# A change to a kernel

A Trainium2 kernel in raw Bass. Each change is traced through the code before it is run; then its result is given, and at the end why.

## The inputs

From the reference program:

~~~python
kernel_name = 'mk_adj_preln_d4_adj_r2_7f5823'
~~~

The reference program's inputs, by name, type and shape:

~~~text
x: float32 [4096, 128]
adj: float32 [4096, 4096]
L0_gnn_weight: float32 [128, 128]
L0_gnn_bias: float32 [128]
L1_gnn_beta: float32 [1]
L2_gnn_W: float32 [128, 128]
L2_gnn_b: float32 [128]
L3_gnn_kernels: float32 [2, 128, 64]
L3_gnn_att_kernels: float32 [2, 128]
~~~

## The kernel

This version passes the check below. Parts that the changes do not touch are left out, as marked.

~~~python
from contextlib import ExitStack
import concourse.bass as bass
from concourse import mybir
P = 128
F = 128
N = 4096
T = N // P
HEADS = 2
FH = F // HEADS
NB = 512
J = N // NB
GRID = P // HEADS
LN_EPS = 1e-5
COS_EPS = 1e-7
F32_MIN = -3.4028234663852886e38
ALU = mybir.AluOpType
ACT = mybir.ActivationFunctionType
F32 = mybir.dt.float32
BF16 = mybir.dt.bfloat16
FP8 = mybir.dt.float8e4
I32 = mybir.dt.int32
U8 = mybir.dt.uint8
AX_X = mybir.AxisListType.X
RMAX = bass.bass_isa.ReduceOp.max
class Tally:
    def __init__(self, sem):
        self.sem, self.n = sem, 0
    def up(self, ins):
        ins.then_inc(self.sem, 1)
        self.n = self.n + 1
        return ins
    def wait(self, eng):
        eng.wait_ge(self.sem, self.n)
class looped:
    def __init__(self, eng, count, *tallies):
        self.eng, self.count, self.tallies = eng, count, tallies
    def __enter__(self):
        self.cm = self.eng.Fori(0, self.count)
        i = self.cm.__enter__()
        self.base = [t.n for t, _ in self.tallies]
        for (t, per), b in zip(self.tallies, self.base):
            t.n = i * per + b
        return i
    def __exit__(self, *exc):
        r = self.cm.__exit__(*exc)
        for (t, per), b in zip(self.tallies, self.base):
            t.n = b + self.count * per
        return r
def build(nc, x, adj_t, w0, b0, beta, w2t, b2, k3, att, out):
    with ExitStack() as ctx:
        def sb(name, shape, dt):
            return ctx.enter_context(nc.sbuf_tensor(name, shape, dt))
        sems = {}
        def sem(name):
            if name not in sems:
                sems[name] = ctx.enter_context(nc.semaphore(name))
            return sems[name]
        table = nc.dram_tensor("v_table", (N, F), F32).ap()
        deg_dram = nc.dram_tensor("deg_rows", (N,), F32).ap()
        adj8 = sb("adj8", [P, T, N], FP8)
        ONE8 = 56.0
        adj_u8 = adj8[:].bitcast(U8)
        arena = sb("arena", [P, 73984 // 4], F32)
        def view(at, nbytes, dt):
            v = arena[:, at // 4:(at + nbytes) // 4]
            return v if dt == F32 else v.bitcast(dt)
        SPLIT_W = 3 * F + 2
        x0 = view(0, 16384, F32).rearrange("p (i f) -> p i f", f=F)
        ht0 = view(24704, 16384, F32)
        gs = view(0, 24704, BF16).rearrange("p (t c) -> p t c", c=SPLIT_W)
        ring0 = view(41088, 8192, F32).rearrange("p (b c) -> p b c", c=NB)
        STAGES, TQ, NQ = 4, 4, 256
        stage = view(49408, 16384, F32).rearrange("p (s t n) -> p s t n", s=STAGES, n=NQ)
        vring = view(24704, 1024, F32).rearrange("p (b f) -> p b f", b=2)
        xr = view(0, 16384, F32).rearrange("p (i f) -> p i f", f=F)
        ht = view(16384, 16384, F32)
        tp = view(32768, 16384, F32).rearrange("p (t f) -> p t f", f=F)
        dt_ = view(32768, 16384, F32)
        hp = view(32768, 16640, F32).rearrange("p (t c) -> p t c", c=130)
        gs2 = view(32768, 24704, BF16).rearrange("p (t c) -> p t c", c=SPLIT_W)
        vt = view(49408, 16384, F32)
        norm_bc = view(49408, 16384, F32)
        work = view(65792, 8192, F32).rearrange("p (b c) -> p b c", c=NB)
        junk = view(65792, 8192, BF16)[:, 0:2048]
        over_j = sb("over_j", [P, NB], BF16)[:]
        ind = view(49408, 4096, FP8).rearrange("p (t k) -> p t k", k=P)
        rows = view(53504, 12288, F32).rearrange("p (r h n) -> p r h n", r=3, n=NB)
        ident = sb("ident", [P, P], F32)
        ident_bf = sb("ident_bf", [P, P], BF16)
# ... lines 90 to 95 left out
        small = sb("small", [P, 512], F32)
# ... lines 97 to 99 left out
        degs = small[:, 288:320]
        degp = small[:, 320:352]
        none = small[:, 352:384]
        normp = small[:, 384:416]
        misc = small[:, 416:512]
        eps_col = misc[:, 0:1]
        beta_col = misc[:, 1:2]
        nbeta = misc[:, 2:3]
# ... lines 108 to 114 left out
        rinv2 = misc[:, 21:25]
        s_col = misc[:, 25:27]
        tneigh = sb("tneigh", [P, T * HEADS], F32)[:].rearrange("p (t h) -> p t h", h=HEADS)
        column = sb("column", [P, 2, T], BF16)
        grid = sb("grid", [P, GRID], F32)
        over_raw = view(53504, 4096, U8)
        over = view(49408, 4096, U8)
# ... lines 122 to 125 left out
        ps = ctx.enter_context(nc.psum_tensor("ps", [P, 8, NB], F32))
        x_rows = x.rearrange("(i q) f -> q i f", q=P)
        out_rows = out.rearrange("(i q) f -> q i f", q=P)
        adj_spread = adj_t.rearrange("(p t) n -> p t n", p=P)
        def spread(a, t, k=1):
            v = a.rearrange("f (p t) -> f t p", t=T)
            if isinstance(t, int) and k == 1:
                return v[:, t, :]
            return v[:, bass.ds(t, k), :].rearrange("f o p -> f (o p)")
        QB = N // NQ
        QT = T // TQ
        HB = 4 * NB
        block = ctx.enter_context(nc.Block())
        def wait_reg(eng, s, value):
            eng.wait_ge(s, value)
            eng.sem_inc(sem("waits_passed"), 1)
        def tile(a, i):
            return a[:, bass.ds(i, 1), :].rearrange("p o f -> p (o f)")
        def col(a, i):
            return a[:, bass.ds(i, 1)]
        def blk(a, j, w=NB):
            return a[:, bass.ds(j * w, w)]
        @block.sync
        def _(sp):
            sp.dma_start(x0, x_rows).then_inc(sem("x0_in"), 16)
            for dst, src in ((w0s[:], w0), (w2s[:], w2t),
                             (k3s[:, 0:F].rearrange("p (h f) -> p h f", h=HEADS), k3.rearrange("h d f -> d h f")),
                             (b0s[:], b0.partition_broadcast(P)), (b2s[:], b2.partition_broadcast(P)),
                             (beta_col, beta.partition_broadcast(P))):
                sp.dma_start(dst, src).then_inc(sem("w_in"), 16)
            with sp.Fori(0, QB) as b:
                for q in range(QT):
                    sp.wait_ge(sem("cast"), b * QT + q + 1)
                    sp.dma_start(stage[:, q % STAGES], adj_spread[:, q * TQ:(q + 1) * TQ, bass.ds(b * NQ, NQ)]
                                 ).then_inc(sem(f"adj_in{q % STAGES}"), 16)
            sp.wait_ge(sem("agg0"), T)
            sp.dma_start(xr, x_rows).then_inc(sem("xr_in"), 16)
            sp.wait_ge(sem("agg0_used"), 2 + T)
            with nc.allow_non_contiguous_dma(reason="one word per node, once"):
                sp.dma_start(deg_dram.rearrange("(i q) -> q i", q=P), degs).then_inc(sem("deg_out"), 16)
            sp.wait_ge(sem("deg_out"), 16)
            sp.dma_start(degp, deg_dram.rearrange("(p t) -> p t", p=P)).then_inc(sem("deg_in"), 16)
            for u in range(2):
                sp.wait_ge(sem(f"v_stored{u}"), 16 * (T // 2))
            sp.dma_start(tp, table.rearrange("(p t) f -> p t f", p=P)).then_inc(sem("tp_in"), 16)
            sp.wait_ge(sem("x2"), 1)
            sp.dma_start(work[:, 0, 0:HEADS * F], att.rearrange("h f -> (h f)").partition_broadcast(P)
                         ).then_inc(sem("att_in"), 16)
            sp.wait_ge(sem("x3"), 1)
            sp.dma_start(out_rows, xr).then_inc(sem("out_stored"), 16)
            sp.wait_ge(sem("out_stored"), 16)
        def dve_front(dve, c, tag, src, ring):
            c.wait(dve)
            for i in range(T):
                c.up(nc.vector.bn_stats(stats[:, i, :], src[:, i, :]))
            c.wait(dve)
            for i in range(T):
                c.up(nc.vector.bn_aggr(mv[:, i, :], stats[:, i, :]))
            c.wait(dve)
            nc.vector.memset(eps_col, LN_EPS).then_inc(sem("var" + tag), 1)
            dve.wait_ge(sem("std" + tag), 1)
            c.up(nc.vector.reciprocal(rstd, rstd))
            c.wait(dve)
            with dve.Fori(0, J // 2) as g2:
                for u in range(2):
                    dve.wait_ge(sem("yt" + tag), g2 * 2 + u + 1)
                    for k in range(4):
                        i = g2 * 8 + u * 4 + k
                        ins = nc.vector.tensor_scalar(ring[:, u, k * F:(k + 1) * F], tile(src, i),
                                                      tile(mv, i)[:, 0:1], col(rstd, i), ALU.subtract, ALU.mult)
                    ins.then_inc(sem("y" + tag), 1)
        def pe_front(pe, tag, ring):
            pe.sem_inc(sem("yt" + tag), 2)
            with pe.Fori(0, J // 2) as g2:
                for u in range(2):
                    pe.wait_ge(sem("y" + tag), g2 * 2 + u + 1)
                    pe.wait_ge(sem("ht" + tag), g2 * 2 + u + 1)
                    for k in range(4):
                        ins = nc.tensor.transpose(ps[:, u, k * F:(k + 1) * F], ring[:, u, k * F:(k + 1) * F], ident[:])
                    ins.then_inc(sem("yt" + tag), 1)
        def act_front(act, tag, dst):
            act.sem_inc(sem("ht" + tag), 2)
            act.wait_ge(sem("var" + tag), 1)
            nc.scalar.activation(rstd, mv[:, :, 1], ACT.Sqrt, bias=eps_col).then_inc(sem("std" + tag), 1)
            with act.Fori(0, J // 2) as g2:
                for u in range(2):
                    act.wait_ge(sem("yt" + tag), g2 * 2 + u + 3)
                    nc.scalar.activation(blk(dst, g2 * 2 + u), ps[:, u, :], ACT.Relu).then_inc(sem("ht" + tag), 1)
        def pe_features(pe, tag, h, w):
            pe.wait_ge(sem("ht" + tag), 2 + J)
            for g2 in range(J // 2):
                for u in range(2):
                    pe.wait_ge(sem("g_read" + tag), g2 * 2 + u + 1)
                    for k in range(4):
                        ins = nc.tensor.matmul(ps[:, 2 + u, k * F:(k + 1) * F], spread(h, g2 * 8 + u * 4 + k), w,
                                               start=True, stop=True)
                    ins.then_inc(sem("g" + tag), 1)
        def act_features(act, tag, ring, dst):
            with act.Fori(0, J // 2) as g2:
                for u in range(2):
                    act.wait_ge(sem("g_read" + tag), g2 * 2 + u + 3)
                    nc.scalar.activation(dst[:, bass.ds(g2 * 8 + u * 4, 4), 0:F],
                                         ring[:, u].rearrange("p (k f) -> p k f", f=F), ACT.Copy
                                         ).then_inc(sem("part1" + tag), 1)
        def dve_features(dve, c, tag, ring, dst, scale):
# ... lines 231 to 253 left out
            nc.vector.memset(zero_col, 0.0).then_inc(sem("split" + tag), 1)
        def pe_aggregate(pe, i, u, tag, src, width, credit_wait):
            pe.wait_ge(sem("agg" + tag + "_used"), credit_wait)
            for t in range(T):
                ins = nc.tensor.matmul(ps[:, u, 0:width], adj8[:, t, i * P:(i + 1) * P], src[:, t, 0:width],
                                       start=(t == 0), stop=(t == T - 1))
            ins.then_inc(sem("agg" + tag), 1)
        @block.gpsimd
        def _(pool):
            nc.gpsimd.memset(ident[:], 0.0).then_inc(sem("id0"), 1)
            nc.gpsimd.memset(ones[:], 1.0).then_inc(sem("id0"), 1)
            nc.gpsimd.iota(grid[:], [[1, GRID]], base=0, channel_multiplier=0,
                           allow_small_or_imprecise_dtypes=True).then_inc(sem("id0"), 1)
            pool.wait_ge(sem("id0"), 3)
            nc.gpsimd.affine_select(out=ident[:], in_=ident[:], compare_op=ALU.not_equal, fill=1.0, base=0,
                                    pattern=[[-1, P]], channel_multiplier=1).then_inc(sem("ident"), 1)
            with pool.Fori(0, T // 2) as b:
                for u in range(2):
                    pool.wait_ge(sem("v"), b * 2 + u + 1)
                    pool.dma_start(table[bass.ds((b * 2 + u) * P, P), :], vring[:, u, :]
                                   ).then_inc(sem(f"v_stored{u}"), 16)
            pool.wait_ge(sem("norm_bc"), J)
            pool.wait_ge(sem("normp"), 1)
            for j in range(J):
                for t in range(T):
                    pool.wait_ge(sem("pv1"), j * T + t + 1)
                    nc.gpsimd.tensor_scalar(work[:, t % 4, :], norm_bc[:, j * NB:(j + 1) * NB], normp[:, t:t + 1], COS_EPS,
                                            ALU.mult, ALU.add).then_inc(sem("den1"), 1)
            pool.wait_ge(sem("trange"), 1)
            nc.gpsimd.partition_all_reduce(trange[:, 4:8], trange[:, 0:4], P, RMAX).then_inc(sem("trange_all"), 1)
        @block.scalar
        def _(act):
# ... lines 286 to 294 left out
            with act.Fori(0, J // 2) as g2:
                for u in range(2):
                    act.wait_ge(sem("vt_ps"), g2 * 2 + u + 1)
                    nc.scalar.activation(blk(vt, g2 * 2 + u), ps[:, u, :], ACT.Copy).then_inc(sem("vt"), 1)
            act.sem_inc(sem("column"), 2)
            with act.Fori(0, N // 2) as n2:
                for p2 in range(2):
                    act.wait_ge(sem("row_max"), n2 * 2 + p2 + 1)
                    nc.scalar.activation(column[:, p2, :], adj_u8[:, :, bass.ds(n2 * 2 + p2, 1)].rearrange("p t o -> p (t o)"),
                                         ACT.Copy, scale=1.0 / ONE8).then_inc(sem("column"), 1)
            act_front(act, "1", ht)
            act.sem_inc(sem("hp"), 2)
# ... lines 307 to 312 left out
            act.wait_ge(sem("sumsq"), 1)
            nc.scalar.activation(normp, normp, ACT.Sqrt).then_inc(sem("normp"), 1)
            act.sem_inc(sem("sumsq_bc"), 2)
            with act.Fori(0, J // 2) as g2:
                for u in range(2):
                    act.wait_ge(sem("sumsq_bc"), g2 * 2 + u + 1)
                    nc.scalar.activation(work[:, u, :], blk(ht, g2 * 2 + u), ACT.Square).then_inc(sem("sq"), 1)
                    act.wait_ge(sem("sumsq_bc"), g2 * 2 + u + 3)
                    nc.scalar.activation(blk(norm_bc, g2 * 2 + u), ps[:, u, :], ACT.Sqrt).then_inc(sem("norm_bc"), 1)
            nc.scalar.preload_act_table(ACT.Exp)
            act.wait_ge(sem("beta"), 1)
            with act.Fori(0, J) as j:
                with act.Fori(0, T // 4) as tt:
                    for u in range(4):
                        act.wait_ge(sem("cos1"), j * T + tt * 4 + u + 5)
                        nc.scalar.activation(work[:, u, :], work[:, u, :], ACT.Exp, bias=nbeta, scale=beta_col
                                             ).then_inc(sem("exp1"), 1)
            act_front(act, "2", ht)
            act.wait_ge(sem("deg1"), 1)
            nc.scalar.activation(degs, degs, ACT.Sqrt).then_inc(sem("deg_sqrt"), 1)
            nc.scalar.activation(degp, degp, ACT.Sqrt).then_inc(sem("deg_sqrt"), 1)
            act_features(act, "2", work, gs2)
            act_front(act, "3", ht)
# ... lines 336 to 348 left out
            with act.Fori(0, J) as j:
# ... lines 350 to 358 left out
                with act.Fori(0, T // 2) as tt:
                    for u in range(2):
                        g = j * T + tt * 2 + u
                        act.wait_ge(sem("pv3"), g + 1)
                        for h in range(HEADS):
                            nc.scalar.activation(work[:, 2 * u + h, :], rows[:, 0, h, :], ACT.Exp,
                                                 bias=tile(tneigh, tt * 2 + u)[:, h:h + 1]).then_inc(sem("ez3"), 1)
                    for u in range(2):
                        for h in range(HEADS):
                            act.wait_ge(sem("score3"), j * (T * 2) + tt * 4 + u * 2 + h + 1)
                            nc.scalar.activation(work[:, 2 * u + h, :], work[:, 2 * u + h, :], ACT.Exp
                                                 ).then_inc(sem("exp3"), 1)
        @block.tensor
        def _(pe):
            pe.wait_ge(sem("ident"), 1)
            pe_front(pe, "0", ring0)
            pe.wait_ge(sem("w_in"), 16 * 6)
            pe_features(pe, "0", ht0, w0s[:])
            pe.wait_ge(sem("split0"), 1)
            for b in range(QB):
                pe.wait_ge(sem("cast"), b * QT + STAGES + QT)
                for u in range(2):
                    pe_aggregate(pe, b * 2 + u, u, "0", gs, 3 * F + 1, b * 2 + u + 1)
            pe.wait_ge(sem("tp_in"), 16)
            pe.wait_ge(sem("agg0_used"), 2 + T)
            for g2 in range(J // 2):
# ... lines 385 to 387 left out
                        ins = nc.tensor.transpose(ps[:, u, k * P:(k + 1) * P], tile(tp, g2 * 8 + u * 4 + k), ident[:])
                    ins.then_inc(sem("vt_ps"), 1)
            pe.wait_ge(sem("vt"), 2 + J)
            with pe.Fori(0, N // 2) as n2:
              for p2 in range(2):
                n = n2 * 2 + p2
                for half in range(2):
                    if half == 0:
                        pe.wait_ge(sem("column"), n + 3)
                    pe.wait_ge(sem("mask_used"), n * 2 + half + 1)
                    for t in range(T // 2):
                        tt = half * (T // 2) + t
                        ins = nc.tensor.matmul(ps[:, 4 * half + t // 4, (t % 4) * P:(t % 4 + 1) * P],
                                               column[:, p2, tt:tt + 1].to_broadcast([P, P]), ident_bf[:],
                                               start=True, stop=True)
                    ins.then_inc(sem("mask"), 1)
            pe.wait_ge(sem("pooled"), 1)
            for g2 in range(J // 2):
                for u in range(2):
                    pe.wait_ge(sem("x0"), g2 * 2 + u + 1)
                    for k in range(4):
                        ins = nc.tensor.transpose(ps[:, u, k * P:(k + 1) * P], blk(dt_, g2 * 8 + u * 4 + k, P), ident[:])
# ... lines 410 to 420 left out
                    pe.wait_ge(sem("sq"), g2 * 2 + u + 1)
                    nc.tensor.matmul(ps[:, u, :], ones[:], work[:, u, :], start=True, stop=True
                                     ).then_inc(sem("sumsq_bc"), 1)
            pe.wait_ge(sem("norm_bc"), J)
            pe.wait_ge(sem("hp"), 2 + J)
            pe.sem_inc(sem("pv1"), 4)
            def dots(j, t, u, g):
                pe.wait_ge(sem("cos1"), g + 1)
                nc.tensor.matmul(ps[:, u, :], spread(ht, t), blk(ht, j), start=True, stop=True).then_inc(sem("dot1"), 1)
            def weigh(t, u, g, first, last):
                pe.wait_ge(sem("prob1"), g + 1)
                for s in range(4):
                    ins = nc.tensor.matmul(ps[:, 4 + s, 0:F + 1], work[:, u, s * P:(s + 1) * P], tile(hp, t)[:, 0:F + 1],
                                           start=first, stop=last)
                ins.then_inc(sem("pv1"), 1)
            def block1(j, last_block):
                pe.wait_ge(sem("x1b"), j + 1)
                for t in range(T):
                    weigh(t, t % 4, j * T + t, t == 0, t == T - 1)
                    if t + 4 < T:
                        dots(j, t + 4, t % 4, j * T + t + 4)
                    elif not last_block:
                        dots(j + 1, t + 4 - T, t % 4, j * T + t + 4)
# ... lines 444 to 472 left out
                ins.then_inc(sem("cnt"), 1)
            pe.wait_ge(sem("over"), 1)
            pe.sem_inc(sem("pv3"), 2)
            with pe.Fori(0, J) as j:
# ... lines 477 to 479 left out
                pe.wait_ge(sem("over_j"), j + 1)
                for h in range(HEADS):
                    nc.tensor.matmul(ps[:, 3 * (1 - h), :], head_ones[:, h, :], over_j, start=True, stop=True
                                     ).then_inc(sem("steps"), 1)
                def weigh3(tt, first, last):
                    for u in range(2):
                        pe.wait_ge(sem("prob3"), j * (T * 2) + tt * 4 + u * 2 + 2)
                        for s in range(4):
                            for h in range(HEADS):
                                ins = nc.tensor.matmul(ps[:, 4 + s, h * (FH + 1):(h + 1) * (FH + 1)],
                                                       work[:, 2 * u + h, s * P:(s + 1) * P],
                                                       cp[:, bass.ds(tt * 2 + u, 1), h, :].rearrange("p o f -> p (o f)"),
                                                       start=(first and u == 0 and h == 0),
                                                       stop=(last and u == 1 and h == 1), skip_group_check=True)
                        ins.then_inc(sem("pv3"), 1)
# ... lines 495 to 499 left out
        def _(dve):
            c = Tally(sem("dve_chain"))
            c.up(nc.vector.memset(zero_col, 0.0))
            dve.wait_ge(sem("ident"), 1)
            c.up(nc.vector.tensor_copy(ident_bf[:], ident[:]))
            dve.wait_ge(sem("x0_in"), 16)
# ... lines 506 to 509 left out
            def activate0(b, stored):
                for u in range(2):
                    i = b * 2 + u
                    dve.wait_ge(sem("agg0"), i + 1)
                    if stored is not None:
                        dve.wait_ge(sem(f"v_stored{u}"), stored)
                    c.up(nc.vector.tensor_reduce(vring[:, u, :], ps[:, u, 0:3 * F].rearrange("p (s f) -> p f s", s=3),
                                                 AX_X, ALU.add))
                    nc.vector.tensor_copy(col(degs, i), ps[:, u, 3 * F:3 * F + 1]).then_inc(sem("agg0_used"), 1)
                    c.wait(dve)
                    c.up(nc.vector.tensor_tensor(vring[:, u, :], vring[:, u, :], b0s[:], ALU.add))
                    c.wait(dve)
                    nc.vector.tensor_scalar(vring[:, u, :], vring[:, u, :], 0.0, None, ALU.max).then_inc(sem("v"), 1)
            activate0(0, None)
            with looped(dve, T // 2 - 1, (c, 4)) as b:
                activate0(b + 1, b * 16 + 16)
            dve.wait_ge(sem("agg0_used"), 2 + T)
            c.up(nc.vector.tensor_scalar(none, degs, 0.0, F32_MIN, ALU.is_equal, ALU.mult))
            dve.wait_ge(sem("vt"), 2 + J)
            dve.sem_inc(sem("mask_used"), 2)
            dve.sem_inc(sem("row_max"), 2)
            with dve.Fori(0, N) as n:
                for half in range(2):
                    if half:
                        dve.wait_ge(sem("mask_used"), n * 2 + half + 2)
                    wait_reg(dve, sem("mask"), n * 2 + half + 1)
                    nc.vector.tensor_tensor_reduce(junk, vt[:, half * HB:(half + 1) * HB],
                                                   ps[:, 4 * half:4 * half + 4, :].rearrange("p b n -> p (b n)"), 1.0,
                                                   rowmax if half else 0.0, ALU.mult, ALU.max,
                                                   rowmax2 if half else rowmax).then_inc(sem("mask_used"), 1)
                dve.wait_ge(sem("mask_used"), n * 2 + 4)
                nc.vector.tensor_copy(col(dt_, n), rowmax2).then_inc(sem("row_max"), 1)
            dve.wait_ge(sem("row_max"), 2 + N)
            nc.vector.memset(zero_col, 0.0).then_inc(sem("pooled"), 1)
            dve.wait_ge(sem("xr_in"), 16)
            dve.sem_inc(sem("x0"), 2)
            with dve.Fori(0, J // 2) as g2:
                for u in range(2):
                    dve.wait_ge(sem("pooled_ps"), g2 * 2 + u + 1)
                    for k in range(4):
                        i = g2 * 8 + u * 4 + k
                        ins = nc.vector.scalar_tensor_tensor(tile(xr, i), ps[:, u, k * P:(k + 1) * P], col(none, i),
                                                             tile(xr, i), ALU.add, ALU.add)
                    ins.then_inc(sem("x0"), 1)
            dve.wait_ge(sem("x0"), 2 + J)
            dve_front(dve, c, "1", xr, work)
            dve.wait_ge(sem("hp"), 2 + J)
            c.up(nc.vector.memset(hp[:, :, F], 1.0))
# ... lines 558 to 563 left out
            c.up(nc.vector.tensor_scalar(nbeta, beta_col, -1.0, None, ALU.mult))
            c.wait(dve)
            nc.vector.tensor_tensor(nbeta, nbeta, beta_col, ALU.min).then_inc(sem("beta"), 1)
            dve.sem_inc(sem("cos1"), 4)
            dve.sem_inc(sem("x1b"), 1)
            with looped(dve, J, (c, T + 1)) as j:
                with looped(dve, T // 4, (c, 4)) as tt:
                    def cosines(u):
                        g = j * T + tt * 4 + u
                        w = work[:, u, :]
                        dve.wait_ge(sem("den1"), g + 1)
                        c.up(nc.vector.reciprocal(w, w))
                        dve.wait_ge(sem("dot1"), g + 1)
                        c.wait(dve)
                        nc.vector.tensor_tensor(w, w, ps[:, u, :], ALU.mult).then_inc(sem("cos1"), 1)
                    def masked(u):
                        w = work[:, u, :]
                        dve.wait_ge(sem("exp1"), j * T + tt * 4 + u + 1)
                        nc.vector.tensor_tensor(w, w, adj_u8[:, bass.ds(tt * 4 + u, 1), bass.ds(j * NB, NB)].rearrange(
                            "p o n -> p (o n)"), ALU.mult).then_inc(sem("prob1"), 1)
                    cosines(0)
                    cosines(1)
# ... lines 586 to 671 left out
                dve.wait_ge(sem("cnt"), j + 1)
# ... lines 673 to 678 left out
                nc.vector.tensor_copy(over_j, blk(over, j)).then_inc(sem("over_j"), 1)
# ... lines 680 to 730 left out
def kernel(**inputs):
# ... lines 732 to 748 left out
    args = [nc.dram_tensor(n, a.shape, _mybir.dt.from_np(a.dtype), kind="ExternalInput").ap()
            for n, a in arrays.items()]
    out = nc.dram_tensor("out_0", (4096, 128), _mybir.dt.float32, kind="ExternalOutput").ap()
# ... lines 752 to 755 left out
~~~

## The check

Each version is built for the chip and then run in the instruction-level simulator with its race detector on. The run must end, and the outputs must be finite and agree with the reference within bounds. A version can fail by a data race, a semaphore race, a deadlock, NaN or inf, wrong values, a read of memory that it has not written, or a refusal by the build. The simulator fills memory that was never written with NaN and refuses most reads of bytes that still belong to an earlier tile.

## Change 1, to the kernel above

~~~diff
--- before.py
+++ after.py
@@ -10,8 +10,14 @@
 NB = 512
 J = N // NB
 GRID = P // HEADS
+CHUNK = 4
+CHUNKS = T // CHUNK
+KEEP = 32
+KEY0 = 134 * P
+GATHERS = 4
 LN_EPS = 1e-5
 COS_EPS = 1e-7
+TINY = 1e-18
 F32_MIN = -3.4028234663852886e38
 ALU = mybir.AluOpType
 ACT = mybir.ActivationFunctionType
@@ -19,9 +25,11 @@
 BF16 = mybir.dt.bfloat16
 FP8 = mybir.dt.float8e4
 I32 = mybir.dt.int32
+U32 = mybir.dt.uint32
 U8 = mybir.dt.uint8
 AX_X = mybir.AxisListType.X
 RMAX = bass.bass_isa.ReduceOp.max
+RADD = bass.bass_isa.ReduceOp.add
 class Tally:
     def __init__(self, sem):
         self.sem, self.n = sem, 0
@@ -55,7 +63,8 @@
             if name not in sems:
                 sems[name] = ctx.enter_context(nc.semaphore(name))
             return sems[name]
-        table = nc.dram_tensor("v_table", (N, F), F32).ap()
+        list_dram = nc.dram_tensor("dense_rows", (2 * N, 1), I32).ap()
+        table = nc.dram_tensor("v_table", (N + 1, F), F32).ap()
         deg_dram = nc.dram_tensor("deg_rows", (N,), F32).ap()
         adj8 = sb("adj8", [P, T, N], FP8)
         ONE8 = 56.0
@@ -71,6 +80,23 @@
         ring0 = view(41088, 8192, F32).rearrange("p (b c) -> p b c", c=NB)
         STAGES, TQ, NQ = 4, 4, 256
         stage = view(49408, 16384, F32).rearrange("p (s t n) -> p s t n", s=STAGES, n=NQ)
+        key_diag = view(41088, 8192, BF16).rearrange("p (t k) -> p t k", k=P)
+        slots = view(65792, 512, F32).rearrange("p (b k) -> p b k", b=2)
+        keys = view(25728, 4096, F32).rearrange("p (i k) -> p i k", k=KEEP)
+        tmp = [view(b, 4096, I32) for b in (0, 4096)]
+        tri = view(8192, 512, F32)
+        flag = view(8704, 128, F32)
+        cnt = view(8832, 128, F32)
+        seen = view(8960, 128, F32)
+        pos = view(9088, 128, I32)
+        posf = view(9216, 128, F32)
+        ids = view(9344, 128, I32)
+        scan = view(9472, 512, F32).rearrange("p (b w i) -> p b w i", b=2, w=2)
+        tile_max = view(9984, 256, F32).rearrange("p (w i) -> p w i", w=2)
+        rows_list = view(0, 16384, I32)[0:1, :]
+        pooled = view(16384, 16384, F32).rearrange("p (i f) -> p i f", f=F)
+        index = view(65792, 4096, I32).rearrange("p (i k) -> p i k", k=KEEP)
+        gathered = view(69888, 2048, F32).rearrange("p (s f) -> p s f", f=F)
         vring = view(24704, 1024, F32).rearrange("p (b f) -> p b f", b=2)
         xr = view(0, 16384, F32).rearrange("p (i f) -> p i f", f=F)
         ht = view(16384, 16384, F32)
@@ -79,10 +105,9 @@
         hp = view(32768, 16640, F32).rearrange("p (t c) -> p t c", c=130)
         gs2 = view(32768, 24704, BF16).rearrange("p (t c) -> p t c", c=SPLIT_W)
         vt = view(49408, 16384, F32)
-        norm_bc = view(49408, 16384, F32)
+        inv_bc = view(49408, 16384, F32)
         work = view(65792, 8192, F32).rearrange("p (b c) -> p b c", c=NB)
-        junk = view(65792, 8192, BF16)[:, 0:2048]
-        over_j = sb("over_j", [P, NB], BF16)[:]
+        junk = view(71936, 2048, U8)
         ind = view(49408, 4096, FP8).rearrange("p (t k) -> p t k", k=P)
         rows = view(53504, 12288, F32).rearrange("p (r h n) -> p r h n", r=3, n=NB)
         ident = sb("ident", [P, P], F32)
@@ -101,6 +126,7 @@
         degp = small[:, 320:352]
         none = small[:, 352:384]
         normp = small[:, 384:416]
+        neg_eps_inv = normp
         misc = small[:, 416:512]
         eps_col = misc[:, 0:1]
         beta_col = misc[:, 1:2]
@@ -115,7 +141,12 @@
         rinv2 = misc[:, 21:25]
         s_col = misc[:, 25:27]
         tneigh = sb("tneigh", [P, T * HEADS], F32)[:].rearrange("p (t h) -> p t h", h=HEADS)
-        column = sb("column", [P, 2, T], BF16)
+        control = sb("control", [P, 4, T], I32)
+        index_now = sb("index_now", [P, GATHERS], I32)[:]
+        best = view(66304, 128, F32)
+        key_col = misc[:, 28:29]
+        column = view(49152, 64, BF16)
+        over_j = small[:, 0:256].bitcast(BF16)
         grid = sb("grid", [P, GRID], F32)
         over_raw = view(53504, 4096, U8)
         over = view(49408, 4096, U8)
@@ -158,8 +189,6 @@
                     sp.wait_ge(sem("cast"), b * QT + q + 1)
                     sp.dma_start(stage[:, q % STAGES], adj_spread[:, q * TQ:(q + 1) * TQ, bass.ds(b * NQ, NQ)]
                                  ).then_inc(sem(f"adj_in{q % STAGES}"), 16)
-            sp.wait_ge(sem("agg0"), T)
-            sp.dma_start(xr, x_rows).then_inc(sem("xr_in"), 16)
             sp.wait_ge(sem("agg0_used"), 2 + T)
             with nc.allow_non_contiguous_dma(reason="one word per node, once"):
                 sp.dma_start(deg_dram.rearrange("(i q) -> q i", q=P), degs).then_inc(sem("deg_out"), 16)
@@ -167,7 +196,11 @@
             sp.dma_start(degp, deg_dram.rearrange("(p t) -> p t", p=P)).then_inc(sem("deg_in"), 16)
             for u in range(2):
                 sp.wait_ge(sem(f"v_stored{u}"), 16 * (T // 2))
-            sp.dma_start(tp, table.rearrange("(p t) f -> p t f", p=P)).then_inc(sem("tp_in"), 16)
+            sp.dma_start(tp, table[0:N].rearrange("(p t) f -> p t f", p=P)).then_inc(sem("tp_in"), 16)
+            sp.wait_ge(sem("row_put"), 16 * T)
+            sp.dma_start(rows_list, list_dram[0:N].rearrange("n o -> o n")).then_inc(sem("rows_in"), 16)
+            sp.wait_ge(sem("pooled"), 1)
+            sp.dma_start(xr, x_rows).then_inc(sem("xr_in"), 16)
             sp.wait_ge(sem("x2"), 1)
             sp.dma_start(work[:, 0, 0:HEADS * F], att.rearrange("h f -> (h f)").partition_broadcast(P)
                          ).then_inc(sem("att_in"), 16)
@@ -267,17 +300,58 @@
             pool.wait_ge(sem("id0"), 3)
             nc.gpsimd.affine_select(out=ident[:], in_=ident[:], compare_op=ALU.not_equal, fill=1.0, base=0,
                                     pattern=[[-1, P]], channel_multiplier=1).then_inc(sem("ident"), 1)
+            nc.gpsimd.iota(key_col, [[0, 1]], base=P, channel_multiplier=1,
+                           allow_small_or_imprecise_dtypes=True).then_inc(sem("key_col"), 1)
+            pool.wait_ge(sem("key_col"), 1)
+            pool.wait_ge(sem("ident"), 1)
+            pool.wait_ge(sem("split0"), 1)
+            for t in range(T):
+                ins = nc.gpsimd.tensor_scalar(key_diag[:, t, :], ident[:], key_col, float(2 ** t), ALU.mult, ALU.mult)
+            ins.then_inc(sem("key_diag"), 1)
             with pool.Fori(0, T // 2) as b:
                 for u in range(2):
                     pool.wait_ge(sem("v"), b * 2 + u + 1)
                     pool.dma_start(table[bass.ds((b * 2 + u) * P, P), :], vring[:, u, :]
                                    ).then_inc(sem(f"v_stored{u}"), 16)
-            pool.wait_ge(sem("norm_bc"), J)
-            pool.wait_ge(sem("normp"), 1)
+            pool.wait_ge(sem("agg0"), T)
+            nc.gpsimd.memset(tri, 0.0).then_inc(sem("tri0"), 1)
+            pool.wait_ge(sem("tri0"), 1)
+            pool.dma_start(table[N:N + 1, :], tri[0:1, :]).then_inc(sem("zero_row"), 16)
+            pool.wait_ge(sem("zero_row"), 16)
+            nc.gpsimd.affine_select(out=tri, in_=tri, compare_op=ALU.is_ge, fill=1.0, base=0,
+                                    pattern=[[-1, P]], channel_multiplier=1).then_inc(sem("tri"), 1)
+            nc.gpsimd.iota(ids, [[P, T]], base=0, channel_multiplier=1).then_inc(sem("ids"), 1)
+            pool.wait_ge(sem("flag"), 1)
+            nc.gpsimd.partition_all_reduce(tile_max[:, 0, :], seen, P, RMAX).then_inc(sem("tile_max"), 1)
+            nc.gpsimd.partition_all_reduce(tile_max[:, 1, :], flag, P, RADD).then_inc(sem("tile_max"), 1)
+            pool.wait_ge(sem("ids"), 1)
+            pool.wait_ge(sem("pos"), 1)
+            for i in range(T):
+                pool.indirect_dma_start(list_dram, bass.IndirectOffsetOnAxis(pos[:, i:i + 1].bitcast(U32), 0),
+                                        ids[:, i:i + 1], None).then_inc(sem("row_put"), 16)
+            for u in range(2):
+                pool.wait_ge(sem(f"v_stored{u}"), 16 * (T // 2))
+            with pool.Fori(0, T) as i:
+                turns = pool.value_load(control[0:1, 0, bass.ds(i, 1)], min_val=1, max_val=KEEP // GATHERS)
+                before = pool.value_load(control[0:1, 1, bass.ds(i, 1)], min_val=0, max_val=T * KEEP // GATHERS)
+                with pool.Fori(0, turns) as k:
+                    turn = before + k
+                    for half in range(2):
+                        h = GATHERS // 2
+                        pool.wait_ge(sem("used"), turn * GATHERS + half * h + h)
+                        nc.gpsimd.tensor_copy(index_now[:, half * h:(half + 1) * h],
+                                              index[:, bass.ds(i, 1), bass.ds(k * GATHERS + half * h, h)].rearrange(
+                                                  "p o k -> p (o k)")).then_inc(sem("index_now"), 1)
+                        wait_reg(pool, sem("index_now"), turn * 2 + half + 1)
+                        for s in range(half * h, (half + 1) * h):
+                            pool.indirect_dma_start(gathered[:, s, :], None, table,
+                                                    bass.IndirectOffsetOnAxis(index_now[:, s:s + 1].bitcast(U32), 0)
+                                                    ).then_inc(sem(f"gathered{s}"), 16)
+            pool.wait_ge(sem("unit"), J)
             for j in range(J):
                 for t in range(T):
                     pool.wait_ge(sem("pv1"), j * T + t + 1)
-                    nc.gpsimd.tensor_scalar(work[:, t % 4, :], norm_bc[:, j * NB:(j + 1) * NB], normp[:, t:t + 1], COS_EPS,
+                    nc.gpsimd.tensor_scalar(work[:, t % 4, :], inv_bc[:, j * NB:(j + 1) * NB], neg_eps_inv[:, t:t + 1], 1.0,
                                             ALU.mult, ALU.add).then_inc(sem("den1"), 1)
             pool.wait_ge(sem("trange"), 1)
             nc.gpsimd.partition_all_reduce(trange[:, 4:8], trange[:, 0:4], P, RMAX).then_inc(sem("trange_all"), 1)
@@ -296,11 +370,14 @@
                 for u in range(2):
                     act.wait_ge(sem("vt_ps"), g2 * 2 + u + 1)
                     nc.scalar.activation(blk(vt, g2 * 2 + u), ps[:, u, :], ACT.Copy).then_inc(sem("vt"), 1)
-            act.sem_inc(sem("column"), 2)
-            with act.Fori(0, N // 2) as n2:
-                for p2 in range(2):
-                    act.wait_ge(sem("row_max"), n2 * 2 + p2 + 1)
-                    nc.scalar.activation(column[:, p2, :], adj_u8[:, :, bass.ds(n2 * 2 + p2, 1)].rearrange("p t o -> p (t o)"),
+            act.wait_ge(sem("rows_in"), 16)
+            act.wait_ge(sem("control"), 1)
+            count = act.value_load(control[0:1, 2, T - 1:T], min_val=0, max_val=N)
+            with act.If(count > 0):
+                with act.Fori(0, count) as r:
+                    n = act.value_load(rows_list[:, bass.ds(r, 1)], min_val=0, max_val=N - 1)
+                    act.wait_ge(sem("mask"), r * 2 + 2)
+                    nc.scalar.activation(column[:], adj_u8[:, :, bass.ds(n, 1)].rearrange("p t o -> p (t o)"),
                                          ACT.Copy, scale=1.0 / ONE8).then_inc(sem("column"), 1)
             act_front(act, "1", ht)
             act.sem_inc(sem("hp"), 2)
@@ -318,7 +395,7 @@
                     act.wait_ge(sem("sumsq_bc"), g2 * 2 + u + 1)
                     nc.scalar.activation(work[:, u, :], blk(ht, g2 * 2 + u), ACT.Square).then_inc(sem("sq"), 1)
                     act.wait_ge(sem("sumsq_bc"), g2 * 2 + u + 3)
-                    nc.scalar.activation(blk(norm_bc, g2 * 2 + u), ps[:, u, :], ACT.Sqrt).then_inc(sem("norm_bc"), 1)
+                    nc.scalar.activation(blk(inv_bc, g2 * 2 + u), ps[:, u, :], ACT.Sqrt).then_inc(sem("norm_bc"), 1)
             nc.scalar.preload_act_table(ACT.Exp)
             act.wait_ge(sem("beta"), 1)
             with act.Fori(0, J) as j:
@@ -378,7 +455,21 @@
             for b in range(QB):
                 pe.wait_ge(sem("cast"), b * QT + STAGES + QT)
                 for u in range(2):
-                    pe_aggregate(pe, b * 2 + u, u, "0", gs, 3 * F + 1, b * 2 + u + 1)
+                    i = b * 2 + u
+                    pe_aggregate(pe, i, u, "0", gs, 3 * F + 1, i + 1)
+                    if i == 0:
+                        pe.wait_ge(sem("key_diag"), 1)
+                    for k in range(CHUNKS):
+                        if i * CHUNKS + k >= 4:
+                            pe.wait_ge(sem("ranked"), i * CHUNKS + k - 3)
+                        for t in range(CHUNK):
+                            tt = k * CHUNK + t
+                            ins = nc.tensor.matmul(ps[:, 4 + k % 4, t * P:(t + 1) * P], adj8[:, tt, i * P:(i + 1) * P],
+                                                   key_diag[:, tt, :], start=True, stop=True)
+                        ins.then_inc(sem("key_ps"), 1)
+            pe.wait_ge(sem("tri"), 1)
+            pe.wait_ge(sem("flag"), 1)
+            nc.tensor.matmul(ps[:, 2, 0:T], tri, flag, start=True, stop=True).then_inc(sem("rank"), 1)
             pe.wait_ge(sem("tp_in"), 16)
             pe.wait_ge(sem("agg0_used"), 2 + T)
             for g2 in range(J // 2):
@@ -388,19 +479,21 @@
                         ins = nc.tensor.transpose(ps[:, u, k * P:(k + 1) * P], tile(tp, g2 * 8 + u * 4 + k), ident[:])
                     ins.then_inc(sem("vt_ps"), 1)
             pe.wait_ge(sem("vt"), 2 + J)
-            with pe.Fori(0, N // 2) as n2:
-              for p2 in range(2):
-                n = n2 * 2 + p2
-                for half in range(2):
-                    if half == 0:
-                        pe.wait_ge(sem("column"), n + 3)
-                    pe.wait_ge(sem("mask_used"), n * 2 + half + 1)
-                    for t in range(T // 2):
-                        tt = half * (T // 2) + t
-                        ins = nc.tensor.matmul(ps[:, 4 * half + t // 4, (t % 4) * P:(t % 4 + 1) * P],
-                                               column[:, p2, tt:tt + 1].to_broadcast([P, P]), ident_bf[:],
-                                               start=True, stop=True)
-                    ins.then_inc(sem("mask"), 1)
+            pe.sem_inc(sem("mask"), 2)
+            pe.wait_ge(sem("control"), 1)
+            pe.wait_ge(sem("ranked"), CHUNKS * T)
+            count = pe.value_load(control[0:1, 2, T - 1:T], min_val=0, max_val=N)
+            with pe.If(count > 0):
+                with pe.Fori(0, count) as r:
+                    pe.wait_ge(sem("column"), r + 1)
+                    for half in range(2):
+                        pe.wait_ge(sem("mask_used"), r * 2 + half + 1)
+                        for t in range(T // 2):
+                            tt = half * (T // 2) + t
+                            ins = nc.tensor.matmul(ps[:, 4 * half + t // 4, (t % 4) * P:(t % 4 + 1) * P],
+                                                   column[:, tt:tt + 1].to_broadcast([P, P]), ident_bf[:],
+                                                   start=True, stop=True)
+                        ins.then_inc(sem("mask"), 1)
             pe.wait_ge(sem("pooled"), 1)
             for g2 in range(J // 2):
                 for u in range(2):
@@ -421,7 +514,7 @@
                     pe.wait_ge(sem("sq"), g2 * 2 + u + 1)
                     nc.tensor.matmul(ps[:, u, :], ones[:], work[:, u, :], start=True, stop=True
                                      ).then_inc(sem("sumsq_bc"), 1)
-            pe.wait_ge(sem("norm_bc"), J)
+            pe.wait_ge(sem("unit"), J)
             pe.wait_ge(sem("hp"), 2 + J)
             pe.sem_inc(sem("pv1"), 4)
             def dots(j, t, u, g):
@@ -520,38 +613,132 @@
                     c.up(nc.vector.tensor_tensor(vring[:, u, :], vring[:, u, :], b0s[:], ALU.add))
                     c.wait(dve)
                     nc.vector.tensor_scalar(vring[:, u, :], vring[:, u, :], 0.0, None, ALU.max).then_inc(sem("v"), 1)
+                    for k in range(CHUNKS):
+                        dve.wait_ge(sem("key_ps"), i * CHUNKS + k + 1)
+                        nc.vector.max(slots[:, u, k * 8:(k + 1) * 8], ps[:, 4 + k % 4, :]).then_inc(sem("ranked"), 1)
+                    wait_reg(dve, sem("ranked"), i * CHUNKS + CHUNKS)
+                    for k in range(KEEP // 8):
+                        c.up(nc.vector.max(best[:, k * 8:(k + 1) * 8], slots[:, u, :]))
+                        if k < KEEP // 8 - 1:
+                            wait_reg(dve, c.sem, c.n)
+                            c.up(nc.vector.match_replace(slots[:, u, :], best[:, k * 8:(k + 1) * 8], slots[:, u, :], 0.0))
+                            wait_reg(dve, c.sem, c.n)
+                    c.wait(dve)
+                    c.up(nc.vector.tensor_copy(tile(keys, i), best))
             activate0(0, None)
-            with looped(dve, T // 2 - 1, (c, 4)) as b:
+            with looped(dve, T // 2 - 1, (c, 2 * (2 + 2 * (KEEP // 8)))) as b:
                 activate0(b + 1, b * 16 + 16)
             dve.wait_ge(sem("agg0_used"), 2 + T)
             c.up(nc.vector.tensor_scalar(none, degs, 0.0, F32_MIN, ALU.is_equal, ALU.mult))
+            allk = keys.rearrange("p i k -> p (i k)")
+            f0 = tmp[0].bitcast(F32)
+            c.wait(dve)
+            c.up(nc.vector.tensor_scalar(f0, allk, 0.0, None, ALU.is_gt))
+            c.wait(dve)
+            c.up(nc.vector.tensor_reduce(cnt, f0.rearrange("p (i k) -> p i k", k=KEEP), AX_X, ALU.add))
+            c.wait(dve)
+            c.up(nc.vector.tensor_tensor(flag, cnt, degs, ALU.is_lt))
+            c.wait(dve)
+            c.up(nc.vector.tensor_tensor(seen, cnt, flag, ALU.mult))
+            c.wait(dve)
+            nc.vector.tensor_tensor(seen, cnt, seen, ALU.subtract).then_inc(sem("flag"), 1)
+            flat = index.rearrange("p i k -> p (i k)")
+            c.up(nc.vector.tensor_scalar(flat, allk.bitcast(I32), 16, 7, ALU.logical_shift_right,
+                                         ALU.logical_shift_right))
+            c.up(nc.vector.tensor_scalar(tmp[0], allk.bitcast(I32), 16, P - 1, ALU.logical_shift_right, ALU.bitwise_and))
+            c.wait(dve)
+            c.up(nc.vector.tensor_scalar(tmp[0], tmp[0], float(T), -float(KEY0 // P), ALU.mult, ALU.add))
+            c.wait(dve)
+            c.up(nc.vector.tensor_tensor(flat, flat, tmp[0], ALU.add))
+            c.wait(dve)
+            c.up(nc.vector.tensor_scalar(tmp[1], flat, 0.0, float(N + KEY0 // P), ALU.is_lt, ALU.mult))
+            c.wait(dve)
+            nc.vector.tensor_tensor(flat, flat, tmp[1], ALU.add).then_inc(sem("index"), 1)
+            dve.wait_ge(sem("tile_max"), 2)
+            c.up(nc.vector.tensor_scalar(control[:, 0, :], tile_max[:, 0, :], float(GATHERS - 1), None, ALU.add))
+            c.wait(dve)
+            c.up(nc.vector.tensor_scalar(control[:, 0, :], control[:, 0, :], GATHERS.bit_length() - 1, None,
+                                         ALU.logical_shift_right))
+            c.wait(dve)
+            c.up(nc.vector.tensor_scalar(control[:, 0, :], control[:, 0, :], 1.0, None, ALU.max))
+            c.wait(dve)
+            c.up(nc.vector.tensor_copy(scan[:, 0, 0, :], control[:, 0, :]))
+            c.up(nc.vector.tensor_copy(scan[:, 0, 1, :], tile_max[:, 1, :]))
+            a, step = 0, 1
+            while step < T:
+                c.wait(dve)
+                c.up(nc.vector.tensor_copy(scan[:, 1 - a, :, 0:step], scan[:, a, :, 0:step]))
+                c.up(nc.vector.tensor_tensor(scan[:, 1 - a, :, step:T], scan[:, a, :, step:T], scan[:, a, :, 0:T - step],
+                                             ALU.add))
+                a, step = 1 - a, 2 * step
+            c.wait(dve)
+            c.up(nc.vector.tensor_copy(control[:, 3, :], scan[:, a, 0, :]))
+            c.up(nc.vector.tensor_tensor(control[:, 1, :], scan[:, a, 0, :], control[:, 0, :], ALU.subtract))
+            c.wait(dve)
+            nc.vector.tensor_copy(control[:, 2, :], scan[:, a, 1, :]).then_inc(sem("control"), 1)
+            c.up(nc.vector.tensor_tensor(posf, scan[:, a, 1, :], tile_max[:, 1, :], ALU.subtract))
+            dve.wait_ge(sem("rank"), 1)
+            c.wait(dve)
+            c.up(nc.vector.tensor_tensor(posf, posf, ps[:, 2, 0:T], ALU.add))
+            dve.wait_ge(sem("ids"), 1)
+            c.up(nc.vector.tensor_scalar(cnt, ids, float(N), None, ALU.add))
+            c.wait(dve)
+            c.up(nc.vector.tensor_tensor(posf, posf, cnt, ALU.subtract))
+            c.wait(dve)
+            c.up(nc.vector.tensor_tensor(posf, posf, flag, ALU.mult))
+            c.wait(dve)
+            nc.vector.tensor_tensor(pos, posf, cnt, ALU.add).then_inc(sem("pos"), 1)
+            c.up(nc.vector.memset(pooled, 0.0))
             dve.wait_ge(sem("vt"), 2 + J)
+            c.up(nc.vector.memset(dt_, 0.0))
+            c.wait(dve)
             dve.sem_inc(sem("mask_used"), 2)
-            dve.sem_inc(sem("row_max"), 2)
-            with dve.Fori(0, N) as n:
+            dve.sem_inc(sem("used"), GATHERS)
+            dve.wait_ge(sem("rows_in"), 16)
+            dense = dve.value_load(control[0:1, 2, T - 1:T], min_val=0, max_val=N)
+            every = dve.value_load(control[0:1, 3, T - 1:T], min_val=1, max_val=T * KEEP // GATHERS)
+            def dense_row(r):
+                n = dve.value_load(rows_list[:, bass.ds(r, 1)], min_val=0, max_val=N - 1)
                 for half in range(2):
                     if half:
-                        dve.wait_ge(sem("mask_used"), n * 2 + half + 2)
-                    wait_reg(dve, sem("mask"), n * 2 + half + 1)
+                        dve.wait_ge(sem("mask_used"), r * 2 + 3)
+                    wait_reg(dve, sem("mask"), r * 2 + half + 3)
                     nc.vector.tensor_tensor_reduce(junk, vt[:, half * HB:(half + 1) * HB],
                                                    ps[:, 4 * half:4 * half + 4, :].rearrange("p b n -> p (b n)"), 1.0,
                                                    rowmax if half else 0.0, ALU.mult, ALU.max,
                                                    rowmax2 if half else rowmax).then_inc(sem("mask_used"), 1)
-                dve.wait_ge(sem("mask_used"), n * 2 + 4)
+                dve.wait_ge(sem("mask_used"), r * 2 + 4)
                 nc.vector.tensor_copy(col(dt_, n), rowmax2).then_inc(sem("row_max"), 1)
-            dve.wait_ge(sem("row_max"), 2 + N)
+            with dve.Fori(0, T) as i:
+                turns = dve.value_load(control[0:1, 0, bass.ds(i, 1)], min_val=1, max_val=KEEP // GATHERS)
+                before = dve.value_load(control[0:1, 1, bass.ds(i, 1)], min_val=0, max_val=T * KEEP // GATHERS)
+                with dve.Fori(0, turns) as k:
+                    turn = before + k
+                    for s in range(GATHERS):
+                        dve.wait_ge(sem(f"gathered{s}"), turn * 16 + 16)
+                        dve.wait_ge(sem("used"), turn * GATHERS + GATHERS + s)
+                        nc.vector.tensor_tensor(tile(pooled, i), tile(pooled, i), gathered[:, s, :], ALU.max
+                                                ).then_inc(sem("used"), 1)
+                    with dve.If(turn < dense):
+                        dense_row(turn)
+            with dve.If(dense > every):
+                with dve.Fori(every, dense) as r:
+                    dense_row(r)
             nc.vector.memset(zero_col, 0.0).then_inc(sem("pooled"), 1)
             dve.wait_ge(sem("xr_in"), 16)
             dve.sem_inc(sem("x0"), 2)
             with dve.Fori(0, J // 2) as g2:
                 for u in range(2):
                     dve.wait_ge(sem("pooled_ps"), g2 * 2 + u + 1)
+                    four = pooled[:, bass.ds(g2 * 8 + u * 4, 4), :].rearrange("p k f -> p (k f)")
+                    nc.vector.tensor_tensor(four, four, ps[:, u, :], ALU.max).then_inc(sem("x0"), 1)
+                    dve.wait_ge(sem("x0"), g2 * 2 + u + 3)
                     for k in range(4):
                         i = g2 * 8 + u * 4 + k
-                        ins = nc.vector.scalar_tensor_tensor(tile(xr, i), ps[:, u, k * P:(k + 1) * P], col(none, i),
+                        ins = nc.vector.scalar_tensor_tensor(tile(xr, i), tile(pooled, i), col(none, i),
                                                              tile(xr, i), ALU.add, ALU.add)
-                    ins.then_inc(sem("x0"), 1)
-            dve.wait_ge(sem("x0"), 2 + J)
+                    ins.then_inc(sem("x0_sum"), 1)
+            dve.wait_ge(sem("x0_sum"), J)
             dve_front(dve, c, "1", xr, work)
             dve.wait_ge(sem("hp"), 2 + J)
             c.up(nc.vector.memset(hp[:, :, F], 1.0))
@@ -564,17 +751,29 @@
             c.up(nc.vector.tensor_scalar(nbeta, beta_col, -1.0, None, ALU.mult))
             c.wait(dve)
             nc.vector.tensor_tensor(nbeta, nbeta, beta_col, ALU.min).then_inc(sem("beta"), 1)
+            dve.wait_ge(sem("normp"), 1)
+            c.up(nc.vector.tensor_scalar(normp, normp, TINY, None, ALU.max))
+            c.wait(dve)
+            c.up(nc.vector.reciprocal(normp, normp))
+            c.wait(dve)
+            c.up(nc.vector.tensor_scalar(neg_eps_inv, normp, -COS_EPS, None, ALU.mult))
+            with looped(dve, J, (c, 2)) as j:
+                dve.wait_ge(sem("norm_bc"), j + 1)
+                r = blk(inv_bc, j)
+                c.up(nc.vector.tensor_scalar(r, r, TINY, None, ALU.max))
+                c.wait(dve)
+                c.up(nc.vector.reciprocal(r, r))
+                c.wait(dve)
+                nc.vector.tensor_tensor(blk(ht, j), blk(ht, j), r, ALU.mult).then_inc(sem("unit"), 1)
             dve.sem_inc(sem("cos1"), 4)
             dve.sem_inc(sem("x1b"), 1)
-            with looped(dve, J, (c, T + 1)) as j:
-                with looped(dve, T // 4, (c, 4)) as tt:
+            with looped(dve, J, (c, 1)) as j:
+                with dve.Fori(0, T // 4) as tt:
                     def cosines(u):
                         g = j * T + tt * 4 + u
                         w = work[:, u, :]
                         dve.wait_ge(sem("den1"), g + 1)
-                        c.up(nc.vector.reciprocal(w, w))
                         dve.wait_ge(sem("dot1"), g + 1)
-                        c.wait(dve)
                         nc.vector.tensor_tensor(w, w, ps[:, u, :], ALU.mult).then_inc(sem("cos1"), 1)
                     def masked(u):
                         w = work[:, u, :]
~~~

### Trace

1. Hunks in order.
 - Constants CHUNK=4, CHUNKS=8, KEEP=32, GATHERS=4, TINY.
 - `list_dram` is added; `table` grows to N+1 rows.
 - New arena views: `key_diag` 41088–49280, `slots` 65792–66304, `keys` 25728–29824, `tmp` 0–8192, small lists 8192–10240, `rows_list` 0–16384, `pooled` 16384–32768, `index` 65792–69888, `gathered` 69888–71936, `junk` 71936–73984, `best` 66304–66432, `column` 49152–49216. `over_j` moves into `small`.
 - SP: the `xr` load moves after `pooled`; the `rows_list` load is added.
 - Pool: `key_diag` build, zero row, `tri`, `ids`, two all-reduces, scatter into `list_dram`, gathers, a new den1 formula.
 - ACT: the column loop runs over `count` rows.
 - PE: key matmuls into banks 4–7, rank matmul into bank 2, mask loop over `count`.
 - DVE: ranking, list building, gather maxima, dense rows, normalisation of `ht`, shorter `cosines`.

2. Key encoding. `key_diag[p,t,k]` holds (128+p)·2^t on the diagonal, exact in bf16. In fp32 the bits shifted right by 16 are (134+t)·128+p. The index code gives `flat` = 134+t, and `tmp[0]` = 32p−134, whose sum is 32p+t, the `(p t)` row of `adj_spread`. A zero key gives −134, raised by N+134 to N, the zero row of `table`. Correct, and in range of N+1 rows.

3. Key banks. Chunk g = 8i+k uses bank 4+g%4 and waits `ranked` ≥ g−3, so chunk g−4 has been read. At g=4 the wait is 1, at g=255 it is 252. DVE waits `key_ps` ≥ g+1. This closes.

4. Tally. In `activate0`, each u adds: reduce 1, bias 1, max 4, match_replace 3, copy 1 = 10. Two give 20, and `2 * (2 + 2 * (KEEP // 8))` is 20. Later `(c, T + 1)` becomes `(c, 1)` as the 32 reciprocals are removed. Both match.

5. Who else owns the bytes of `key_diag`, first as to its write? `ring0` is the same 41088–49280. Pool waits `split0` ≥ 1 before writing, the mark PE also takes as the end of the feature stage. The lines of `dve_features` before it are left out; nothing printed contradicts that mark. PE waits `key_diag` ≥ 1 at i=0.

6. Now the end of life of `key_diag`. `tp` is `view(32768, 16384, F32)`, bytes 32768–49152, overlapping `key_diag` from 41088 to 49152. The writer is `sp.dma_start(tp, table[0:N]...)`. Its preceding waits are `agg0_used` ≥ 2+T, `deg_out` ≥ 16, and `v_stored0`, `v_stored1` ≥ 256. Does any imply that PE has finished the key matmuls of i=31?
 - `agg0_used` reaches 34 at the `degs` copy of i=31. Of PE's work on tile 31 that copy needs only `agg0` ≥ 32, which PE posts in `pe_aggregate`, before the key chunks of i=31.
 - `deg_out` follows from that.
 - `v_stored` at 256 needs `v` = 32, posted by the `ALU.max` of i=31. In the DVE stream that line stands before `dve.wait_ge(sem("key_ps"), i * CHUNKS + k + 1)`.
 So none of these depends on `key_ps` or `ranked` of the last tile.

7. The same place by numbers. For i=31 PE chunks are g=248 to 255. Chunk 252 waits `ranked` ≥ 249, posted by DVE only after `v` has reached 32. Chunks 252–255 read `key_diag[:, 16:32]`, bytes 45184–49280. Meanwhile Pool may store vring and SP may then start the load of `tp`, which covers 45184–49152. PE reads and the DMA writes the same bytes with no semaphore between them. `pe.wait_ge(sem("tp_in"), 16)` orders PE after the load, not the load after PE. SP is its own queue, so no queue order helps. The stores and `deg_out` take time, so the values may happen to survive, but time is not an order. This is a real unordered pair.

8. Before the change this load had only `agg0_used` and the stores to respect, which explains why the waits were sufficient then: bytes 41088–49152 held nothing live during aggregation.

9. A second look: `pooled` 16384–32768 covers `vring` 24704–25728. `c.up(nc.vector.memset(pooled, 0.0))` stands before any DVE wait on the last stores; DVE's own loop waits reach only 14·16+16 = 240 of 256. Pool waits `zero_row`, issued later on its queue, before it raises `tile_max`, which DVE awaits. The Trainium skill says a later descriptor's completion on one queue guarantees that earlier ones have finished reading, and that SWDGE posts from all 16 engines. So on the chip that read side is probably covered; in terms of semaphores it has no direct wait. Possible, ranked below step 7.

10. Rest of the arena. `tmp` and `tri` lie over `gs`: DVE has `agg0_used` ≥ 34 and Pool has `agg0` ≥ T first. `rows_list` lies over `flag`, `pos`, `ids`; the load waits `row_put` ≥ 16·T, which follows `pos`, `rank` and the scatter reads. `column` at 49152 touches the tail of `key_diag`; ACT writes it only after `rows_in` and `mask` ≥ 2, and PE posts that 2 after its key matmuls. These close.

11. Gather credits. `used` starts at 4. Turn 0 waits 2 then 4; turn 1 half 0 waits 6, after slots 0 and 1 are consumed. DVE waits `gathered{s}` ≥ 16·(turn+1), one semaphore per slot. The last turn repeats the pattern. No deadlock.

12. Dense rows. `mask` starts at 2, ACT waits 2r+2, DVE waits 2r+3 and 2r+4; `mask_used` starts at 2, PE waits 2r+1 and 2r+2. Row 0 and row 1 run without a stall. Bank 2 is free again since `pos` precedes `column`. `rows_list` copies list entries above the count that were never scattered, but only r < count is loaded into registers; whether the copy of never-written int32 words is refused is open.

13. Cosines. Both operands come from normalised `ht`; PE and Pool wait `unit` ≥ J, and the `c.wait` inside that loop covers `neg_eps_inv`. A zero row gives a finite factor near −1e29 times dot 0. The numbers hold.

14. Forecast. The firmest fault is the `tp` load over `key_diag` while PE still reads it for tile 31: unordered on every schedule, whatever the data. The `pooled` memset over `vring` is a weaker fault of the same kind. The race detector should report a data race.

Verdict before the run: it fails with a data race (chance of passing: 9 in 100).

### Result

The version failed with a data race.

~~~text
RaceCondition: Single-core race (core 0)
WRITE(arena) without proper synchronization with prior op READ(arena) which is PE instruction #2081, but this WRITE is only synchronized with PE instructions through #2080. The current op is SDMA packets on HWDGE queue of SP (qSPDynamicHW) engines 0,1,2,3,4,5,6,7,8,9,10,11,12,13,14,15 (#137 on engine 0).
Prior Instruction I-3982 :  PE Matmult wait:S[ranked]>=245 out=[dt.float32@ps_set+2048:[[4096, 128], [1, 128]]] in=[dt.bfloat16@arena_set+20544:[[36992, 128], [1, 128]], dt.float8e4@adj8_set+3968:[[131072, 128], [1, 128]]] start_tensor_calc=True stop_tensor_calc=True tile_size=(128, 128) tile_position=(0, 0) 
Current Instruction I-138 :  SP DMACopy wait:S[v_stored1]>=256 out=[dt.float32@arena_set+8192:[[18496, 128], [1, 4096]]] in=[dt.float32@v_table_set:[[4096, 128], [1, 4096]]] queue=qSPDynamicHW mode=Copy oob_is_err=True cce_op=AluOpType.bypass single_packet=False ant_dge_precooked=True  update:S[tp_in]+=16
~~~

## Why change 1 failed

Another version passed the same check. Against the failing version:

~~~diff
--- before.py
+++ after.py
@@ -196,6 +196,7 @@
             sp.dma_start(degp, deg_dram.rearrange("(p t) -> p t", p=P)).then_inc(sem("deg_in"), 16)
             for u in range(2):
                 sp.wait_ge(sem(f"v_stored{u}"), 16 * (T // 2))
+            sp.wait_ge(sem("key_ps"), CHUNKS * T)
             sp.dma_start(tp, table[0:N].rearrange("(p t) f -> p t f", p=P)).then_inc(sem("tp_in"), 16)
             sp.wait_ge(sem("row_put"), 16 * T)
             sp.dma_start(rows_list, list_dram[0:N].rearrange("n o -> o n")).then_inc(sem("rows_in"), 16)
@@ -317,7 +318,9 @@
             nc.gpsimd.memset(tri, 0.0).then_inc(sem("tri0"), 1)
             pool.wait_ge(sem("tri0"), 1)
             pool.dma_start(table[N:N + 1, :], tri[0:1, :]).then_inc(sem("zero_row"), 16)
-            pool.wait_ge(sem("zero_row"), 16)
+            pool.dma_start(list_dram[0:N].rearrange("(p t) o -> p (t o)", p=P), tri[:, 0:T].bitcast(I32)
+                           ).then_inc(sem("zero_row"), 16)
+            pool.wait_ge(sem("zero_row"), 32)
             nc.gpsimd.affine_select(out=tri, in_=tri, compare_op=ALU.is_ge, fill=1.0, base=0,
                                     pattern=[[-1, P]], channel_multiplier=1).then_inc(sem("tri"), 1)
             nc.gpsimd.iota(ids, [[P, T]], base=0, channel_multiplier=1).then_inc(sem("ids"), 1)
@@ -614,7 +617,7 @@
                     c.wait(dve)
                     nc.vector.tensor_scalar(vring[:, u, :], vring[:, u, :], 0.0, None, ALU.max).then_inc(sem("v"), 1)
                     for k in range(CHUNKS):
-                        dve.wait_ge(sem("key_ps"), i * CHUNKS + k + 1)
+                        wait_reg(dve, sem("key_ps"), i * CHUNKS + k + 1)
                         nc.vector.max(slots[:, u, k * 8:(k + 1) * 8], ps[:, 4 + k % 4, :]).then_inc(sem("ranked"), 1)
                     wait_reg(dve, sem("ranked"), i * CHUNKS + CHUNKS)
                     for k in range(KEEP // 8):
@@ -761,7 +764,7 @@
                 dve.wait_ge(sem("norm_bc"), j + 1)
                 r = blk(inv_bc, j)
                 c.up(nc.vector.tensor_scalar(r, r, TINY, None, ALU.max))
-                c.wait(dve)
+                wait_reg(dve, c.sem, c.n)
                 c.up(nc.vector.reciprocal(r, r))
                 c.wait(dve)
                 nc.vector.tensor_tensor(blk(ht, j), blk(ht, j), r, ALU.mult).then_inc(sem("unit"), 1)
~~~

The reused bytes cause it. `key_diag` is `view(41088, 8192, BF16)`, bytes 41088 to 49280, and `tp` is `view(32768, 16384, F32)`, bytes 32768 to 49152.

The message's read is bf16 offset 20544, byte 41088. With `adj8_set+3968` = 31·128 and `S[ranked]>=245`, it is the first key matmul of tile 31, chunk 248. The write starts at F32 offset 8192, byte 32768, so it is the `tp` load.

SP waits `agg0_used`, `deg_out` and `v_stored0`/`v_stored1` ≥ 256. Through PE these reach back only to `agg0`, which `pe_aggregate` raises before the key chunks. DVE raises `v` for tile 31 before waiting for that tile's `key_ps`. Hence "only synchronized with PE instructions through #2080", likely the last aggregation matmul.

The repair `sp.wait_ge(sem("key_ps"), CHUNKS * T)` waits for 256. That increment hangs on each chunk's last matmul, and the TensorE page says matmuls complete in program order, so this is a cure.

The deciding rule, that engines are unsynchronised without a semaphore, is in the Trainium skill's architecture page. The hazard is therefore real on a chip; whether the DMA overtakes the matmuls there was not run.

The trace in hindsight. The forecast was right. Steps 6 and 7 decided it: the waits before the `tp` load reach PE only through `agg0`. One clause is not borne out: step 14 calls the `pooled` memset over `vring` a weaker fault.

The message names chunk 248, at byte 41088; step 7 numbered chunk 248 among those of tile 31 and worked through 252 to 255, which are unordered for the same reason.

Step 5, and step 8 in part, rested on `dve_features`, which is left out.

Step 9's pair, the `pooled` memset over `vring`, stays in the passing version: DVE still has no direct wait beyond 240 of 256. The checker accepted that version and reported no race there, which fits step 9's own argument that the wait for `zero_row` covers the earlier reads on that queue. On a chip this was not run. Step 12's doubt about unscattered list words is not settled by this result.

To carry over. When a change puts a new operand into reused arena bytes, find the next writer of those bytes and check that its waits follow the operand's last read, not merely an earlier increment on the reading engine's queue.
